# A change to a kernel

A Trainium2 kernel in raw Bass. Each change is traced through the code before it is run; then its result is given, and at the end why.

## The inputs

From the reference program:

~~~python
kernel_name = 'mk_seq_preln_d1_jaxref_r8_788ef5'
~~~

The reference program's inputs, by name, type and shape:

~~~text
L0_attn_x: float32 [16, 256, 256]
L0_attn_wq: float32 [256, 256]
L0_attn_wk: float32 [256, 256]
L0_attn_wv: float32 [256, 256]
L0_attn_wo: float32 [256, 256]
L0_ffn_gate_cp: float32 [2033]
L0_ffn_up_cp: float32 [2033]
L0_ffn_down_cp: float32 [2033]
~~~

## The kernel

This version passes the check below. Parts that the changes do not touch are left out, as marked.

~~~python
from contextlib import ExitStack
import numpy as np
import concourse.bass as bass
from concourse import mybir
F32 = mybir.dt.float32
F32R = mybir.dt.float32r
BF16 = mybir.dt.bfloat16
ALU = mybir.AluOpType
ACT = mybir.ActivationFunctionType
AX = mybir.AxisListType
B, S, D = 16, 256, 256
H, DH = 16, 16
INTER = 1024
WINDOW = 32
AHEAD = WINDOW // 2
EPS = 1e-5
SCALE = DH ** -0.5
NEG = -1e30
SEQS = 2
T = SEQS * S
TURNS = B // SEQS
TT = T // 128
KB = D // 128
IB = INTER // 128
NP = H // 2
NG = H // 4
J1 = 128 - AHEAD
W1 = S - J1
STACK = 64
MROW = 3 * DH
COMPRESSION = 128.9
NW = INTER * D
NC = max(16, int(NW / COMPRESSION))
NI = NC - 1
def spline_grid():
    t = np.linspace(0.0, NC - 1.0, NW, dtype=np.float64)
    i = np.clip(np.floor(t).astype(np.int64), 0, NC - 2)
    f = (t - i).astype(np.float32)
    first = np.searchsorted(i, np.arange(NI))
    return i, f, first, np.append(first[1:], NW) - first
GRID_I, GRID_F, FIRST, COUNT = spline_grid()
LEN = int(COUNT.min())
GI = -(-NI // 128)
assert COUNT.max() == LEN + 1
def fraction_table():
    table = np.zeros((GI * 128, LEN + 1), np.float32)
    for i in range(NI):
        table[i, :COUNT[i]] = GRID_F[FIRST[i]:FIRST[i] + COUNT[i]]
    return np.ascontiguousarray(table.reshape(GI, 128, LEN + 1).transpose(1, 0, 2)).reshape(128, -1)
def spline_runs():
    runs, i = [], 0
    while i < NI:
        n = 1
        while i + n < NI and (i + n) % 128 and FIRST[i + n] - FIRST[i] == LEN * n:
            n += 1
        runs.append((i, n))
        i += n
    return runs
N_S = SEQS * NP * 2
N_G = SEQS * NG
S1_AHEAD = 5
NORM = [("ln1a", 0), ("ln1b", 0), ("ln1a", 1), ("ln1b", 1)]
FRONT = ([("zt", 0), ("zt", 1)]
         + [("qk", i) for i in range(4)] + [("load", s) for s in range(SEQS)]
         + [("s1", i) for i in range(2 * S1_AHEAD)])
LATE = [("ot", 2), ("ot", 3), ("on", 1), ("ln2b", 0), ("xr", 1), ("wo", 2), ("wo", 3), ("z2", 0),
        ("ln2a", 1), ("ln2b", 1), ("z2", 1)]
def order(back, front, norm, early=()):
    early = dict(early)
    def chosen(*steps):
        out = []
        for name in " ".join(steps).split():
            what = name.rstrip("0123456789")
            step = (what.rstrip("_"), int(name[len(what):]))
            if step in LATE or step[0] in ("gua", "gu", "ic", "dna", "dn"):
                there = back
            elif step[0] in ("x", "ln1a", "ln1b"):
                there = norm
            elif step[0] in ("zt", "qk", "load") or (step[0] == "s1" and step[1] < 2 * S1_AHEAD):
                there = front
            else:
                there = True
            out += ([step] if there else []) + early.get(step, [])
        return out
    def pair(k):
        return f"s1_{2 * k} s1_{2 * k + 1}"
    steps = chosen("xr1 ot2 v0", pair(5), "ot3 v1 ln2b0", pair(6), "on1 v2 v3 zt0 wo2 wo3 zt1", pair(7),
                   "qk0 ln2a1 mt0 qk1 ln2b1 z2_0 qk2 z2_1 qk3 x0")
    steps += chosen("gua0 gu0 gua1 gu1 gua2 gu2 ic0 gua3 gu3 gua4 gu4 ic1 gua5 gu5")
    fill = ["gua6 ic2", "gu6", "gua7", "gu7", "gua8 ic3", "gu8", "gua9 gu9", "av0", "gua10 ic4", "gu10", "gua11 gu11",
            "av1", "gua12 ic5", "gu12", "gua13 gu13", "av2"]
    for h in range(NP):
        steps += chosen(f"sc{h}", fill[2 * h], pair(NP + h), fill[2 * h + 1])
    steps += chosen("mt1 load0 gua14 gu14 ic6 av3 gua15 gu15 ic7")
    fill = ["dna0", "ln1a0", "dna1", "ot0 ln1a1", "dn0 ln1b0", "ot1 ln1b1", "dn1", "av4", "dna2", "on0", "dn2", "av5 xr0", "dna3", "dn3",
            "av6", ""]
    for h in range(NP, 2 * NP):
        steps += chosen(f"sc{h}", fill[2 * (h - NP)])
        if h >= 2 * NP - S1_AHEAD:
            steps += chosen(pair(h - 2 * NP + S1_AHEAD))
        steps += chosen(fill[2 * (h - NP) + 1])
    steps += chosen("load1 wo0 av7 wo1 ln2a0")
    return steps + early.get("end", [])
BACK_ONLY = (LATE + [(what, i) for ib in range(IB)
                     for what, i in (("gua", 2 * ib), ("gu", 2 * ib), ("gua", 2 * ib + 1), ("gu", 2 * ib + 1), ("ic", ib))]
             + [(what, j) for j in range(TT) for what in ("dna", "dn")])
def at(turn, each, n):
    t, off = turn
    return t * each + (off * each + n + 1)
def build(nc, x, wqk, wv, wo, points, fractions, ident, identb, upper, out):
    ctx = ExitStack()
    with ctx:
        def sb(name, shape, dt=F32):
            return ctx.enter_context(nc.sbuf_tensor(name, shape, dt))
        def sem(name):
            return ctx.enter_context(nc.semaphore(name))
        qk_scratch = nc.dram_tensor("qk_scratch", (2, SEQS, 2, 2, DH, NP, S), F32, kind="Internal").ap()
        w_scratch = nc.dram_tensor("w_scratch", (3, NW), F32, kind="Internal").ap()
        ID = sb("ID", [128, 128])
        IDB = sb("IDB", [128, 128], BF16)
        UP = sb("UP", [128, 128], BF16)
        WQKh = sb("WQKh", [128, KB, 2 * D], F32R)
        WQKl = sb("WQKl", [128, KB, 2 * D], F32R)
        WV = sb("WV", [128, KB, 2 * D], F32R)
        WO = sb("WO", [128, KB, 2 * D], F32R)
        WGUh = sb("WGUh", [128, 2, KB, INTER], F32R)
        WGUl = sb("WGUl", [128, 2, KB, INTER], F32R)
        WD = sb("WD", [128, IB, 2 * D], F32R)
        X = sb("X", [128, TT, D])
        X1 = sb("X1", [128, TT, D])
        Z = sb("Z", [128, TT, D])
        ST, MV, VE, RSTD = ([sb(f"{n}{i}", [128, TT] + w) for i in range(2)]
                            for n, w in (("ST", [6]), ("MV", [2]), ("VE", []), ("RSTD", [])))
        HALF = sb("HALF", [128, SEQS])
        ZT = sb("ZT", [128, 2, KB, T], F32R)
        YT = sb("YT", [128, 2, KB, T], F32R)
        QKE = sb("QKE", [128, 2, T], F32R)
        QM = sb("QM", [128, NP, 2, T], F32R)
        KS = sb("KS", [128, NP, T], F32R)
        V = sb("V", [128, TT, H, 2, DH])
        M = sb("M", [128, SEQS, 2, H])
        P0 = sb("P0", [128, 2, 4, S])
        P1 = sb("P1", [128, 2, 4, W1])
        OT = sb("OT", [128, NG, S])
        R = sb("R", [128, H])
        VC = sb("VC", [128, D])
        MT = VC[0:H, :]
        QK_OUT = [i.rearrange("p j d -> p (j d)").rearrange("p (a t) -> p a t", a=2).bitcast(F32R)
                  for i in (P0[:, 0, :, :], P0[:, 1, :, :], QKE[:, :, :], X[:, :, :])]
        with ExitStack() as early:
            FR = early.enter_context(nc.sbuf_tensor("FR", [128, GI, LEN + 1], F32))
            SW = early.enter_context(nc.sbuf_tensor("SW", [128, 3, GI, LEN + 1], F32))
            CP = early.enter_context(nc.sbuf_tensor("CP", [128, 3, 4, GI], F32))
            CO = early.enter_context(nc.sbuf_tensor("CO", [128, 3, 3, GI], F32))
            CT = early.enter_context(nc.sbuf_tensor("CT", [128, 3, GI], F32))
        WN = SW[:, :, :, :].rearrange("p m g s -> p (m g s)")[:, 0:3 * 2 * INTER].rearrange(
            "p (m c) -> p m c", m=3)
        GU = sb("GU", [128, 2, T])
        IN = sb("IN", [128, IB, 2, T], F32R)
        RAW = P0[:, :, :, :].rearrange("p a b c -> p (a b c)")
        bank = [ctx.enter_context(nc.psum_tensor(f"bank{i}", [128, 512], F32)) for i in range(8)]
        S_BANK = bank[0:2]
        AV_BANK = bank[2]
        TURN_BANK = bank[3]
        LIN_BANK = bank[4:8]
        TURN_KT = TURN_BANK[:].rearrange("p (k t) -> p k t", k=KB)
        const_loaded, raw_loaded, points_loaded, w_stored, wn_loaded = map(sem, (
            "const_loaded", "raw_loaded", "points_loaded", "w_stored", "wn_loaded"))
        x_loaded = sem("x_loaded")
        xr_loaded, m_loaded, y_stored, qm_loaded, ks_loaded, zero_loaded = (
            [sem(f"{n}{s}") for s in range(SEQS)]
            for n in ("xr_loaded", "m_loaded", "y_stored", "qm_loaded", "ks_loaded", "zero_loaded"))
        qk_stored = [sem(f"qk_stored{n}") for n in range(4)]
        filled, raw_high, raw_low, coef_done, affine_done, cubic_done, spline_done, wt_done, wt_high, wt_low = map(
            sem, ("filled", "raw_high", "raw_low", "coef_done", "affine_done", "cubic_done", "spline_done",
                  "wt_done", "wt_high", "wt_low"))
        z_turned, qk_done, v_prod, s1_done, mt_turned, st_done, av_done, o_turned, on_turned, wo_prod = map(sem, (
            "z_turned", "qk_done", "v_prod", "s1_done", "mt_turned", "st_done", "av_done", "o_turned",
            "on_turned", "wo_prod"))
        z2_turned, gu_prod, dn_prod = map(sem, ("z2_turned", "gu_prod", "dn_prod"))
        z_high, qk_high, v_half, exp_done, ot_done, on_high, z2_high, tanh_done, in_high = map(
            sem, ("z_high", "qk_high", "v_half", "exp_done", "ot_done", "on_high", "z2_high",
                  "tanh_done", "in_high"))
        step_done, z_low, qk_split, v_done, max_done, mt_done, o_done, on_low, x1_done, z2_low = map(sem, (
            "step_done", "z_low", "qk_split", "v_done", "max_done", "mt_done", "o_done", "on_low", "x1_done",
            "z2_low"))
        gate_done, up_done, y_done, bn_on = map(sem, ("gate_done", "up_done", "y_done", "bn_on"))
        var_done, rstd_done, rows_done = ([sem(f"{n}{i}") for i in range(2)] for n in ("var", "rstd", "rows"))
        sel_done, in_low, pool_on = map(sem, ("sel_done", "in_low", "pool_on"))
        loop_sems = [x_loaded,
                     z_turned, qk_done, v_prod, s1_done, mt_turned, st_done, av_done, o_turned, on_turned,
                     wo_prod, z2_turned, gu_prod, dn_prod, z_high, qk_high, v_half, exp_done, ot_done, on_high,
                     z2_high, tanh_done, in_high, step_done, z_low, qk_split, v_done,
                     max_done, mt_done, o_done, on_low, x1_done, z2_low, gate_done, up_done, y_done, sel_done,
                     in_low] + var_done + rstd_done + rows_done + xr_loaded + m_loaded + y_stored + qk_stored
        loop_sems += qm_loaded + ks_loaded + zero_loaded
        DMA = 16
        N_QS, N_QM, N_ZERO, N_M = 2 * SEQS * DMA, 4 * DMA, 2 * DMA, 2 * DMA
        runs = spline_runs()
        extra = [int(i) for i in np.nonzero(COUNT == LEN + 1)[0]]
        W_PIECES = [(i, n, 0, LEN) for i, n in runs] + [(i, 1, LEN, 1) for i in extra]
        W_CHUNK = 6
        N_CHUNKS = -(-len(W_PIECES) // W_CHUNK)
        stores = [("ws", i) for i in range(N_CHUNKS)]
        EARLY = {("v", 3): [("sd", 2), ("sb", 2)], ("mt", 0): stores[0:1],
                 ("sc", 1): stores[1:2], ("sc", 3): stores[2:3], ("sc", 5): stores[3:4], ("sc", 6): stores[4:5],
                 ("sc", 8): stores[5:6], ("sc", 9): stores[6:7], ("sc", 10): stores[7:] + [("wl", 0)],
                 "end": [("wt", u) for u in range(12)]}
        LOADS = [("raw", 0)] + NORM
        STARTUP = (FRONT + [("x", 0)] + NORM
                   + [("co", 0), ("sa", 0), ("sa", 1), ("sa", 2), ("sd", 0), ("sb", 0), ("sd", 1), ("sb", 1)])
        FIRST_TURN = order(False, True, True, EARLY)
        MIDDLE_TURN = order(True, True, True)
        LAST_FRONT = order(True, True, False)
        LAST_TURN = order(True, False, False)
        def values(tile, h):
            return V[:, tile, h, :, :].rearrange("p a c -> p (a c)")
        def spline_bank(u):
            b = LIN_BANK[u % 4][:, :]
            return b if u < 8 else b.rearrange("p (a n) -> p a n", a=2)
        def spline_part(u, part):
            if u < 8:
                m, kb, half = u // 4, u // 2 % 2, u % 2
                return (WGUh, WGUl)[part][:, m, kb, half * 512:(half + 1) * 512]
            ib = 2 * (u - 8)
            return WD[:, ib:ib + 2, part * D:(part + 1) * D]
        def seq(buf, part, s):
            return buf[:, part, :, s * S:(s + 1) * S]
        def raw(i, n):
            return RAW[:, i * KB * D:(i + n) * KB * D].rearrange("p (k c) -> p k c", k=KB)
        def run(eng, turn):
            turn(LOADS, None, None, None, (0, 0))
            turn(STARTUP, None, None, (0, 0), (0, 1))
            turn(FIRST_TURN, None, (0, 0), (0, 1), (0, 2))
            with eng.Fori(1, TURNS - 2) as t:
                turn(MIDDLE_TURN, (t, -1), (t, 0), (t, 1), (t, 2))
            turn(LAST_FRONT, (TURNS - 3, 0), (TURNS - 2, 0), (TURNS - 1, 0), None)
            turn(LAST_TURN, (TURNS - 2, 0), (TURNS - 1, 0), None, None)
            turn(BACK_ONLY, (TURNS - 1, 0), None, None, None)
        block = ctx.enter_context(nc.Block())
        @block.sync
        def _(sp):
            def rows_of(dram, turn, s=None):
                t, off = turn
                first, n = (0, T) if s is None else (s * S, S)
                if isinstance(t, int):
                    a = (t + off) * T + first
                    v = dram[a:a + n, :]
                else:
                    v = dram[bass.ds(t * T + (off * T + first), n), :]
                return v.rearrange("(j p) d -> p j d", p=128)
            def turn(steps, b, m, f, g):
                for what, n in steps:
                    c = b if (what, n) in LATE else m
                    if what == "raw":
                        sp.dma_start(X[:], rows_of(x, (0, 0))).then_inc(x_loaded, DMA)
                        for dst, src in ((ID, ident), (IDB, identb), (UP, upper)):
                            sp.dma_start(dst[:], src).then_inc(const_loaded, DMA)
                        for i, k, w in ((0, 2, wqk), (2, 1, wv), (3, 1, wo)):
                            sp.dma_start(raw(i, k), w.rearrange("(k p) c -> p k c", p=128)).then_inc(raw_loaded, DMA)
                        sp.dma_start(CP[:], points.rearrange("p (m k g) -> p m k g", m=3, k=4)).then_inc(points_loaded, DMA)
                        sp.dma_start(FR[:], fractions.rearrange("p (g s) -> p g s", g=GI)).then_inc(points_loaded, DMA)
                    elif what == "x":
                        sp.wait_ge(qk_stored[3], at(g, N_QS, 0))
                        sp.dma_start(X[:], rows_of(x, g)).then_inc(x_loaded, DMA)
                    elif what == "mt":
                        sp.wait_ge(mt_done, at(m, SEQS, n + 1))
                        for a in range(2):
                            r = STACK * a + MROW
                            sp.dma_start(QM[r:r + 1, :, a, n * S:(n + 1) * S].bitcast(F32),
                                         MT[a * NP:(a + 1) * NP, :]).then_inc(m_loaded[n], DMA)
                    elif what == "qk":
                        sp.wait_ge(qk_split, at(f, 4, n + 1))
                        w, half = divmod(n, 2)
                        for s in range(SEQS):
                            for part in range(2):
                                sp.dma_start(qk_scratch[w, s, part, :, :, half * 4:half * 4 + 4, :].rearrange(
                                    "a d p t -> p (a d) t"), QK_OUT[n][:, part, s * S:(s + 1) * S].bitcast(F32)
                                ).then_inc(qk_stored[n], DMA)
                    elif what == "load":
                        if m is not None:
                            sp.wait_ge(st_done, at(m, N_S, (n + 1) * 2 * NP))
                        else:
                            sp.wait_ge(filled, 3)
                        tokens = slice(n * S, (n + 1) * S)
                        for a in range(2):
                            r, z = STACK * a + MROW, STACK * (1 - a)
                            sp.dma_start(QM[r:r + 1, :, a, tokens].bitcast(F32),
                                         QM[z:z + 1, :, a, tokens].bitcast(F32)).then_inc(zero_loaded[n], DMA)
                        if n == 0:
                            for i in range(4):
                                sp.wait_ge(qk_stored[i], at(f, N_QS, N_QS))
                        for a in range(2):
                            r = STACK * a
                            q, k = qk_scratch[0, n, :, a], qk_scratch[1, n, :, a]
                            sp.dma_start(QM[r:r + 2 * DH, :, a, tokens].bitcast(F32), q).then_inc(qm_loaded[n], DMA)
                            sp.dma_start(QM[r + 2 * DH:r + 3 * DH, :, a, tokens].bitcast(F32), q[0]).then_inc(qm_loaded[n], DMA)
                            sp.dma_start(KS[r:r + DH, :, tokens].bitcast(F32), k[0]).then_inc(ks_loaded[n], DMA)
                            sp.dma_start(KS[r + DH:r + 3 * DH, :, tokens].bitcast(F32), k).then_inc(ks_loaded[n], DMA)
                    elif what == "dn" and n % 2:
                        s = n // 2
                        sp.wait_ge(y_done, at(b, TT, n + 1))
                        sp.dma_start(rows_of(out, b, s), X1[:, 2 * s:2 * s + 2, :]).then_inc(y_stored[s], DMA)
                    elif what == "xr":
                        if n == 1:
                            sp.wait_ge(y_stored[n], at(c, DMA, 0))
                        elif b is not None:
                            sp.wait_ge(y_stored[n], at(b, DMA, DMA))
                        sp.dma_start(X1[:, 2 * n:2 * n + 2, :], rows_of(x, c, n)).then_inc(xr_loaded[n], DMA)
                    elif what == "ws":
                        if n == 0:
                            sp.wait_ge(spline_done, 3)
                        for i, k, a, w in W_PIECES[n * W_CHUNK:(n + 1) * W_CHUNK]:
                            column, p = divmod(i, 128)
                            c = int(FIRST[i]) + a
                            sp.dma_start(w_scratch[:, c:c + k * w].rearrange("m (p s) -> p m s", s=w),
                                         SW[p:p + k, :, column, a:a + w], allow_slow_non_contiguous=w == 1).then_inc(w_stored, DMA)
                    elif what == "wl":
                        sp.wait_ge(w_stored, DMA * len(W_PIECES))
                        for i, w in enumerate((D, D, INTER)):
                            sp.dma_start(WN[:, i, :].rearrange("p (o c) -> p o c", c=w),
                                         w_scratch[i, :].rearrange("(o p c) -> p o c", p=128, c=w)).then_inc(wn_loaded, DMA)
            for i in loop_sems:
                sp.sem_inc(i, 1)
            run(sp, turn)
            for s in range(SEQS):
                sp.wait_ge(y_stored[s], 1 + DMA * TURNS)
        @block.gpsimd
        def _(pool):
            nc.gpsimd.memset(HALF[:], -0.5).then_inc(filled, 1)
            nc.gpsimd.memset(QM[:].bitcast(F32), 0.0).then_inc(filled, 1)
            pool.wait_ge(filled, 2)
            nc.gpsimd.memset(KS[32:64, :, :].bitcast(F32), 1.0).then_inc(filled, 1)
            pool.wait_ge(filled, 3)
            nc.gpsimd.memset(KS[96:128, :, :].bitcast(F32), 1.0).then_inc(filled, 1)
            pool.wait_ge(filled, 4)
            nc.gpsimd.memset(V[:, :, :, 1, :], 1.0).then_inc(filled, 1)
            def turn(steps, b, m, f, g):
                for what, n in steps:
                    c = b if (what, n) in LATE else m
                    if what in ("ln1a", "ln2a"):
                        i, own = (0, g) if what == "ln1a" else (1, c)
                        j = slice(2 * n, 2 * n + 2)
                        pool.wait_ge(var_done[i], at(own, SEQS, n + 1))
                        nc.gpsimd.tensor_tensor(RSTD[i][:, j], VE[i][:, j], HALF[:], ALU.pow).then_inc(rstd_done[i], 1)
                    elif what == "sc" and n % 2:
                        k = n // 2 % 2
                        pool.wait_ge(exp_done, at(m, N_S, 2 * (n + 1)))
                        pool.sem_inc(pool_on, 1)
                        nc.gpsimd.affine_select(out=P0[:, k, :, 0:J1], in_=P0[:, k, :, 0:J1], pattern=[[0, 4], [1, J1]],
                                                compare_op=ALU.is_ge, fill=0.0, base=AHEAD,
                                                channel_multiplier=-1).then_inc(sel_done, 1)
                        nc.gpsimd.affine_select(out=P1[:, k, :, 0:128], in_=P1[:, k, :, 0:128], pattern=[[0, 4], [1, 128]],
                                                compare_op=ALU.is_ge, fill=0.0, base=J1 + AHEAD - 128,
                                                channel_multiplier=-1).then_inc(sel_done, 1)
                    elif what == "ic":
                        pool.wait_ge(in_high, at(b, IB, n + 1))
                        nc.gpsimd.tensor_tensor(IN[:, n, 1, :], GU[:, n % 2, :], IN[:, n, 0, :].bitcast(F32),
                                                ALU.subtract).then_inc(in_low, 1)
            run(pool, turn)
        @block.scalar
        def _(act):
            copy = lambda dst, src: nc.scalar.activation(dst, src, ACT.Copy)
            def turn(steps, b, m, f, g):
                for what, n in steps:
                    c = b if (what, n) in LATE else m
                    if what == "raw":
                        act.wait_ge(raw_loaded, 3 * DMA)
                        copy(WQKh[:], raw(0, 2)).then_inc(raw_high, 1)
                        copy(WV[:, :, 0:D], raw(2, 1)).then_inc(raw_high, 1)
                        copy(WO[:, :, 0:D], raw(3, 1)).then_inc(raw_high, 1)
                    elif what == "sa":
                        if n == 0:
                            act.wait_ge(points_loaded, 2 * DMA)
                            act.wait_ge(coef_done, 8)
                        for k in range(GI):
                            i = nc.scalar.activation(SW[:, n, k, :], FR[:, k, :], ACT.Identity,
                                                     bias=CO[:, n, 1, k:k + 1], scale=CO[:, n, 2, k:k + 1])
                        i.then_inc(affine_done, 1)
                    elif what == "sb":
                        act.wait_ge(cubic_done, 2 * n + 2)
                        for k in range(GI):
                            p = CP[:, n, 1, k:k + 1] if n < 2 else CT[:, n, k:k + 1]
                            i = nc.scalar.activation(SW[:, n, k, :], SW[:, n, k, :], ACT.Identity, bias=p,
                                                     scale=0.5 if n < 2 else 0.25)
                        i.then_inc(spline_done, 1)
                    elif what == "wt":
                        act.wait_ge(wt_done, n + 1)
                        copy(spline_part(n, 0), spline_bank(n)).then_inc(wt_high, 1)
                    elif what == "zt":
# ... lines 391 to 393 left out
                        copy(seq(ZT, 0, n), TURN_KT).then_inc(z_high, 1)
                    elif what == "qk":
                        act.wait_ge(qk_done, at(f, 4, n + 1))
                        if n == 2:
# ... lines 398 to 446 left out
        def _(dve):
# ... lines 448 to 451 left out
            def low(dst, src, high):
                return tt(dst, src, high.bitcast(F32), ALU.subtract)
            def turn(steps, b, m, f, g):
                whole = steps is not MIDDLE_TURN
                step = [0]
                def own(i):
                    step[0] += 1
                    i.then_inc(step_done, 1)
                    if whole:
                        dve.wait_ge(step_done, 1 + base[0] + step[0])
                    else:
                        dve.wait_ge(step_done, f[0] * N_STEP + (1 + base[0] - N_STEP + step[0]))
                def coef(i):
                    coefs[0] += 1
                    i.then_inc(coef_done, 1)
                    dve.wait_ge(coef_done, coefs[0])
                def cubic(i):
                    cubics[0] += 1
                    i.then_inc(cubic_done, 1)
                    dve.wait_ge(cubic_done, cubics[0])
                def residual(j, done):
                    own(tt(X1[:, j, :], X1[:, j, :], LIN_BANK[j][:, D:2 * D], ALU.add))
                    tt(X1[:, j, :], X1[:, j, :], LIN_BANK[j][:, 0:D], ALU.add).then_inc(done, 1)
                for what, n in steps:
                    c = b if (what, n) in LATE else m
                    if what == "raw":
                        dve.wait_ge(raw_high, 3)
                        low(WQKl[:], raw(0, 2), WQKh[:]).then_inc(raw_low, 1)
                        low(WV[:, :, D:2 * D], raw(2, 1), WV[:, :, 0:D]).then_inc(raw_low, 1)
                        low(WO[:, :, D:2 * D], raw(3, 1), WO[:, :, 0:D]).then_inc(raw_low, 1)
                    elif what == "co":
                        dve.wait_ge(points_loaded, 2 * DMA)
                        p0, p1, p2, p3 = (CP[:, :, i, :] for i in range(4))
                        a1, a2, a3 = (CO[:, :, i, :] for i in range(3))
                        coef(tt(a1, p2, p0, ALU.subtract))
# ... lines 487 to 492 left out
                        coef(ts(CT[:], p1, 0.5, None, ALU.mult))
                    elif what == "sd":
                        dve.wait_ge(affine_done, n + 1)
                        cubic(tt(SW[:, n], SW[:, n], FR[:], ALU.mult))
                        for k in range(GI):
                            i = stt(out=SW[:, n, k, :], in0=SW[:, n, k, :], scalar=CO[:, n, 0, k:k + 1],
                                    in1=FR[:, k, :], op0=ALU.add, op1=ALU.mult)
                        cubic(i)
                    elif what == "wt":
                        dve.wait_ge(wt_high, n + 1)
                        low(spline_part(n, 1), spline_bank(n), spline_part(n, 0)).then_inc(wt_low, 1)
                    elif what in ("ln1a", "ln2a"):
                        i, src = (0, X) if what == "ln1a" else (1, X1)
                        if what == "ln1a":
                            if n == 0:
                                dve.wait_ge(x_loaded, at(g, DMA, DMA))
                        else:
                            dve.wait_ge(x1_done, at(c, TT, 2 * n + 2))
                        js = (2 * n, 2 * n + 1)
                        for j in js:
# ... lines 513 to 529 left out
                    elif what == "qk":
                        dve.wait_ge(qk_high, at(f, 4, n + 1))
                        low(QK_OUT[n][:, 1, :], LIN_BANK[n][:], QK_OUT[n][:, 0, :]).then_inc(qk_split, 1)
                    elif what == "v":
                        dve.wait_ge(v_half, at(m, TT, n + 1))
# ... lines 535 to 564 left out
                    elif what == "wo":
                        if n % 2 == 0:
                            dve.wait_ge(xr_loaded[n // 2], at(c, DMA, DMA))
                        dve.wait_ge(wo_prod, at(c, TT, n + 1))
                        residual(n, x1_done)
# ... lines 570 to 582 left out
                    elif what == "dn":
                        dve.wait_ge(dn_prod, at(b, TT, n + 1))
                        if n == 0:
                            dve.wait_ge(x1_done, at(b, TT, TT))
                        residual(n, y_done)
                if whole:
# ... lines 589 to 593 left out
            N_STEP = 2 * SEQS + 2 * SEQS + TT + TT + TT
            run(dve, turn)
        @block.tensor
        def _(pe):
            mm = nc.tensor.matmul
            turn_to = nc.tensor.transpose
            def turn_rows(src, s, done):
                for k in range(KB):
                    for it in range(2):
                        i = turn_to(TURN_BANK[:, k * S + it * 128:k * S + (it + 1) * 128],
                                    src[:, 2 * s + it, k * 128:(k + 1) * 128], ID[:])
                i.then_inc(done, 1)
            def columns(b, part, wh, wl, act, done):
                for kb in part:
                    mm(b[:], wh[:, kb], act[:, 0, kb, :], start=kb == 0, stop=False)
                    mm(b[:], wh[:, kb], act[:, 1, kb, :], start=False, stop=False)
                    i = mm(b[:], wl[:, kb], act[:, 0, kb, :], start=False, stop=kb == KB - 1)
                if part[-1] == KB - 1:
                    i.then_inc(done, 1)
            def rows(b, blocks, part, act, w, done=None):
                for k in part:
                    if k < blocks - 1:
                        mm(b[:], act(k, 0), w[:, k, :], start=k == 0, stop=False, skip_group_check=True)
                    mm(b[:, 0:D], act(k, 1), w[:, k, 0:D], start=False, stop=False, skip_group_check=True)
                if part[-1] == blocks - 1:
                    mm(b[:], act(k, 0), w[:, k, :], start=False, stop=True, skip_group_check=True).then_inc(done, 1)
            def turn(steps, b, m, f, g):
                for what, n in steps:
                    c = b if (what, n) in LATE else m
                    if what == "raw":
                        pe.wait_ge(const_loaded, 3 * DMA)
                    elif what == "zt":
                        pe.wait_ge(rows_done[0], at(f, TT, 2 * n + 2))
# ... lines 627 to 633 left out
                    elif what == "qk":
# ... lines 635 to 637 left out
                        if n >= 2 and b is not None:
                            pe.wait_ge(x1_done, at(b, TT, n + 1))
                        elif m is not None and n == 0:
                            pe.wait_ge(v_done, at(m, TT, TT))
                        cols = slice(n * 128, (n + 1) * 128)
                        columns(LIN_BANK[n], range(KB), WQKh[:, :, cols], WQKl[:, :, cols], ZT, qk_done)
                    elif what == "v":
                        if b is None:
                            pe.wait_ge(qk_split, at(m, 4, (n + 2) % 4 + 1))
                        elif n == 0:
                            pe.wait_ge(x1_done, at(b, TT, 2))
                        rows(LIN_BANK[(n + 2) % 4], KB, range(KB), lambda k, part: ZT[:, part, k, n * 128:(n + 1) * 128], WV, v_prod)
                    elif what == "s1":
# ... lines 651 to 658 left out
                        if n < 2 * S1_AHEAD and m is not None:
                            pe.wait_ge(exp_done, at(m, N_S, N_S - 2 * S1_AHEAD + n + 1))
                        elif 2 <= n < 2 * NP:
                            pe.wait_ge(max_done, at(own_turn, N_S, n - 1))
# ... lines 663 to 685 left out
                    elif what == "sc":
# ... lines 687 to 689 left out
                        for jt in range(2):
# ... lines 691 to 694 left out
                            elif f is not None and n > 2 * NP - S1_AHEAD:
                                pe.wait_ge(max_done, at(f, N_S, u - 1 - N_S + 2 * S1_AHEAD))
                            else:
                                pe.wait_ge(exp_done, at(m, N_S, u - 1))
                            mm(S_BANK[jt][:, 0:2 * w], KS[:, p, s * S + jt * 128:s * S + jt * 128 + 128],
                               QM[:, p, :, s * S + (S - w):s * S + S], start=True, stop=True).then_inc(st_done, 1)
                    elif what == "av":
                        if n == 0:
                            pe.wait_ge(filled, 5)
                            pe.wait_ge(v_done, at(m, TT, TT))
                        pe.wait_ge(sel_done, at(m, 2 * N_G, 2 * n + 2))
# ... lines 706 to 727 left out
                    elif what == "wo":
                        if n % 2 == 0:
                            pe.wait_ge(on_low, at(c, SEQS, n // 2 + 1))
                        if n >= 2 and m is not None:
                            pe.wait_ge(v_done, at(m, TT, n - 1))
                        elif n >= 2:
                            pe.wait_ge(y_done, at((c[0] - 1, c[1]), TT, n + 1))
                        elif b is not None:
                            pe.wait_ge(y_done, at(b, TT, n + 1))
                        else:
                            pe.wait_ge(qk_split, at(f, 4, n + 1))
                        rows(LIN_BANK[n], KB, range(KB), lambda k, part: YT[:, part, k, n * 128:(n + 1) * 128], WO, wo_prod)
                    elif what == "z2":
                        pe.wait_ge(rows_done[1], at(c, TT, 2 * n + 2))
                        if n == 0 and m is not None:
                            pe.wait_ge(mt_done, at(m, SEQS, 1))
                        elif n == 0:
                            pe.wait_ge(on_low, at(c, SEQS, SEQS))
                        else:
                            pe.wait_ge(z2_low, at(c, SEQS, 1))
                        turn_rows(Z, n, z2_turned)
                    elif what in ("gua", "gu"):
                        if n == 0:
                            pe.wait_ge(z2_low, at(b, SEQS, SEQS))
                        if what == "gua" and n >= 4:
                            pe.wait_ge((gate_done, up_done)[n % 2], at(b, IB, n // 2 - 1))
                        elif what == "gua" and f is not None:
                            pe.wait_ge(qk_split, at(f, 4, n + 1))
                        elif what == "gua" and n == 0:
                            pe.wait_ge(x1_done, at(b, TT, TT))
                            if m is not None:
                                pe.wait_ge(v_done, at(m, TT, TT))
                        cols = slice(n // 2 * 128, (n // 2 + 1) * 128)
# ... lines 761 to 764 left out
                            pe.wait_ge((gate_done, up_done)[n % 2], at(b, IB, IB - 1 + n // 2))
                        if n == 0:
                            pe.wait_ge(in_low, at(b, IB, IB // 2 if what == "dna" else IB))
                        rows(LIN_BANK[n], IB, range(IB // 2) if what == "dna" else range(IB // 2, IB),
                             lambda k, part: IN[:, k, part, n * 128:(n + 1) * 128], WD, dn_prod)
                    elif what == "wt":
                        if n == 0:
                            pe.wait_ge(wn_loaded, 3 * DMA)
                            pe.wait_ge(qk_split, at(f, 4, 4))
                            pe.wait_ge(x1_done, at(m, TT, 2))
                        elif n >= 4:
                            pe.wait_ge(wt_low, n - 3)
                        for q in range(4):
                            if n < 8:
                                w, kb, ob = n // 4, n // 2 % 2, n % 2 * 4 + q
                                src = WN[:, w, ob * D + kb * 128:ob * D + kb * 128 + 128]
                            else:
                                ib, hb = 2 * (n - 8) + q // 2, q % 2
                                src = WN[:, 2, hb * INTER + ib * 128:hb * INTER + ib * 128 + 128]
                            i = turn_to(LIN_BANK[n % 4][:, q * 128:(q + 1) * 128], src, ID[:])
                        i.then_inc(wt_done, 1)
                        if n == 11:
                            pe.wait_ge(wt_low, 12)
            run(pe, turn)
def kernel(L0_attn_x, L0_attn_wq, L0_attn_wk, L0_attn_wv, L0_attn_wo, L0_ffn_gate_cp, L0_ffn_up_cp,
           L0_ffn_down_cp):
    import ml_dtypes
    import concourse.bacc as bacc
    from concourse.bass_utils import run_bass_kernel_spmd
    def windows(cp):
        cp = np.asarray(cp)
        at = np.clip(np.arange(GI * 128)[None, :] + np.arange(-1, 3)[:, None], 0, NC - 1)
        return cp[at].reshape(4, GI, 128)
    points = np.stack([windows(c) for c in (L0_ffn_gate_cp, L0_ffn_up_cp, L0_ffn_down_cp)])
    arrays = {
        "x": np.asarray(L0_attn_x).reshape(B * S, D),
        "wqk": np.concatenate([np.asarray(L0_attn_wq).T, np.asarray(L0_attn_wk).T], axis=1),
        "wv": np.asarray(L0_attn_wv).T,
        "wo": np.asarray(L0_attn_wo).T,
        "points": points.transpose(3, 0, 1, 2).reshape(128, -1),
        "fractions": fraction_table(),
        "ident": np.eye(128, dtype=np.float32),
        "identb": np.eye(128, dtype=ml_dtypes.bfloat16),
        "upper": (np.triu(np.ones((128, 128)), 1) * NEG).astype(ml_dtypes.bfloat16),
    }
    arrays = {k: np.ascontiguousarray(v) for k, v in arrays.items()}
    nc = bacc.Bacc("TRN2", target_bir_lowering=False, num_devices=1)
    args = [nc.dram_tensor(k, v.shape, mybir.dt.from_np(v.dtype), kind="ExternalInput").ap()
            for k, v in arrays.items()]
    out = nc.dram_tensor("out", (B * S, D), F32, kind="ExternalOutput").ap()
    build(nc, *args, out)
    r = run_bass_kernel_spmd(nc, [arrays], core_ids=[0])
    return r.results[0]["out"].reshape(B, S, D)
~~~

## The check

Each version is built for the chip and then run in the instruction-level simulator with its race detector on. The run must end, and the outputs must be finite and agree with the reference within bounds. A version can fail by a data race, a semaphore race, a deadlock, NaN or inf, wrong values, a read of memory that it has not written, or a refusal by the build. The simulator fills memory that was never written with NaN and refuses most reads of bytes that still belong to an earlier tile.

## Change 1, to the kernel above

~~~diff
--- before.py
+++ after.py
@@ -61,8 +61,7 @@
 S1_AHEAD = 5
 NORM = [("ln1a", 0), ("ln1b", 0), ("ln1a", 1), ("ln1b", 1)]
 FRONT = ([("zt", 0), ("zt", 1)]
-         + [("qk", i) for i in range(4)] + [("load", s) for s in range(SEQS)]
-         + [("s1", i) for i in range(2 * S1_AHEAD)])
+         + [("qk", i) for i in range(4)] + [("load", s) for s in range(SEQS)])
 LATE = [("ot", 2), ("ot", 3), ("on", 1), ("ln2b", 0), ("xr", 1), ("wo", 2), ("wo", 3), ("z2", 0),
         ("ln2a", 1), ("ln2b", 1), ("z2", 1)]
 def order(back, front, norm, early=()):
@@ -202,13 +201,11 @@
         W_CHUNK = 6
         N_CHUNKS = -(-len(W_PIECES) // W_CHUNK)
         stores = [("ws", i) for i in range(N_CHUNKS)]
-        EARLY = {("v", 3): [("sd", 2), ("sb", 2)], ("mt", 0): stores[0:1],
-                 ("sc", 1): stores[1:2], ("sc", 3): stores[2:3], ("sc", 5): stores[3:4], ("sc", 6): stores[4:5],
-                 ("sc", 8): stores[5:6], ("sc", 9): stores[6:7], ("sc", 10): stores[7:] + [("wl", 0)],
-                 "end": [("wt", u) for u in range(12)]}
-        LOADS = [("raw", 0)] + NORM
-        STARTUP = (FRONT + [("x", 0)] + NORM
-                   + [("co", 0), ("sa", 0), ("sa", 1), ("sa", 2), ("sd", 0), ("sb", 0), ("sd", 1), ("sb", 1)])
+        first = [("s1", i) for i in range(2 * S1_AHEAD)]
+        LOADS = [("raw", 0)] + NORM + [("fill", 0), ("split", 0)]
+        STARTUP = (FRONT + [("x", 0), ("co", 0), ("sa", 0), ("sa", 1), ("sd", 0), ("sd", 1), ("sa", 2), ("sb", 0), ("sb", 1)]
+                   + first[:4] + [("sd", 2), ("sb", 2)] + stores + [("wl", 0)] + first[4:] + NORM)
+        EARLY = {"end": [("wt", u) for u in range(12)]}
         FIRST_TURN = order(False, True, True, EARLY)
         MIDDLE_TURN = order(True, True, True)
         LAST_FRONT = order(True, True, False)
@@ -307,19 +304,6 @@
                         elif b is not None:
                             sp.wait_ge(y_stored[n], at(b, DMA, DMA))
                         sp.dma_start(X1[:, 2 * n:2 * n + 2, :], rows_of(x, c, n)).then_inc(xr_loaded[n], DMA)
-                    elif what == "ws":
-                        if n == 0:
-                            sp.wait_ge(spline_done, 3)
-                        for i, k, a, w in W_PIECES[n * W_CHUNK:(n + 1) * W_CHUNK]:
-                            column, p = divmod(i, 128)
-                            c = int(FIRST[i]) + a
-                            sp.dma_start(w_scratch[:, c:c + k * w].rearrange("m (p s) -> p m s", s=w),
-                                         SW[p:p + k, :, column, a:a + w], allow_slow_non_contiguous=w == 1).then_inc(w_stored, DMA)
-                    elif what == "wl":
-                        sp.wait_ge(w_stored, DMA * len(W_PIECES))
-                        for i, w in enumerate((D, D, INTER)):
-                            sp.dma_start(WN[:, i, :].rearrange("p (o c) -> p o c", c=w),
-                                         w_scratch[i, :].rearrange("(o p c) -> p o c", p=128, c=w)).then_inc(wn_loaded, DMA)
             for i in loop_sems:
                 sp.sem_inc(i, 1)
             run(sp, turn)
@@ -328,13 +312,6 @@
         @block.gpsimd
         def _(pool):
             nc.gpsimd.memset(HALF[:], -0.5).then_inc(filled, 1)
-            nc.gpsimd.memset(QM[:].bitcast(F32), 0.0).then_inc(filled, 1)
-            pool.wait_ge(filled, 2)
-            nc.gpsimd.memset(KS[32:64, :, :].bitcast(F32), 1.0).then_inc(filled, 1)
-            pool.wait_ge(filled, 3)
-            nc.gpsimd.memset(KS[96:128, :, :].bitcast(F32), 1.0).then_inc(filled, 1)
-            pool.wait_ge(filled, 4)
-            nc.gpsimd.memset(V[:, :, :, 1, :], 1.0).then_inc(filled, 1)
             def turn(steps, b, m, f, g):
                 for what, n in steps:
                     c = b if (what, n) in LATE else m
@@ -353,6 +330,27 @@
                         nc.gpsimd.affine_select(out=P1[:, k, :, 0:128], in_=P1[:, k, :, 0:128], pattern=[[0, 4], [1, 128]],
                                                 compare_op=ALU.is_ge, fill=0.0, base=J1 + AHEAD - 128,
                                                 channel_multiplier=-1).then_inc(sel_done, 1)
+                    elif what == "fill":
+                        nc.gpsimd.memset(QM[:].bitcast(F32), 0.0).then_inc(filled, 1)
+                        pool.wait_ge(filled, 2)
+                        nc.gpsimd.memset(KS[32:64, :, :].bitcast(F32), 1.0).then_inc(filled, 1)
+                        pool.wait_ge(filled, 3)
+                        nc.gpsimd.memset(KS[96:128, :, :].bitcast(F32), 1.0).then_inc(filled, 1)
+                        pool.wait_ge(filled, 4)
+                        nc.gpsimd.memset(V[:, :, :, 1, :], 1.0).then_inc(filled, 1)
+                    elif what == "ws":
+                        if n == 0:
+                            pool.wait_ge(spline_done, 3)
+                        for i, k, a, w in W_PIECES[n * W_CHUNK:(n + 1) * W_CHUNK]:
+                            column, p = divmod(i, 128)
+                            c = int(FIRST[i]) + a
+                            pool.dma_start(w_scratch[:, c:c + k * w].rearrange("m (p s) -> p m s", s=w),
+                                         SW[p:p + k, :, column, a:a + w], allow_slow_non_contiguous=w == 1).then_inc(w_stored, DMA)
+                    elif what == "wl":
+                        pool.wait_ge(w_stored, DMA * len(W_PIECES))
+                        for i, w in enumerate((D, D, INTER)):
+                            pool.dma_start(WN[:, i, :].rearrange("p (o c) -> p o c", c=w),
+                                         w_scratch[i, :].rearrange("(o p c) -> p o c", p=128, c=w)).then_inc(wn_loaded, DMA)
                     elif what == "ic":
                         pool.wait_ge(in_high, at(b, IB, n + 1))
                         nc.gpsimd.tensor_tensor(IN[:, n, 1, :], GU[:, n % 2, :], IN[:, n, 0, :].bitcast(F32),
@@ -364,7 +362,7 @@
             def turn(steps, b, m, f, g):
                 for what, n in steps:
                     c = b if (what, n) in LATE else m
-                    if what == "raw":
+                    if what == "split":
                         act.wait_ge(raw_loaded, 3 * DMA)
                         copy(WQKh[:], raw(0, 2)).then_inc(raw_high, 1)
                         copy(WV[:, :, 0:D], raw(2, 1)).then_inc(raw_high, 1)
@@ -474,7 +472,7 @@
                     tt(X1[:, j, :], X1[:, j, :], LIN_BANK[j][:, 0:D], ALU.add).then_inc(done, 1)
                 for what, n in steps:
                     c = b if (what, n) in LATE else m
-                    if what == "raw":
+                    if what == "split":
                         dve.wait_ge(raw_high, 3)
                         low(WQKl[:], raw(0, 2), WQKh[:]).then_inc(raw_low, 1)
                         low(WV[:, :, D:2 * D], raw(2, 1), WV[:, :, 0:D]).then_inc(raw_low, 1)
~~~

### Trace

1. The hunks, in order.
 - `FRONT` loses its ten `s1` steps.
 - `EARLY` keeps only its `"end"` entry. `LOADS` becomes `raw`, `NORM`, `fill`, `split`. `STARTUP` is reordered and takes in all of `sd`/`sb` 2, `stores`, `wl` and the `s1` steps, with `NORM` last.
 - SP loses `ws` and `wl` (`SW`, `w_scratch`, `WN`; `w_stored`, `wn_loaded`).
 - Pool's preamble keeps only the `HALF` memset. The `QM`, `KS` and `V` memsets and the `filled` waits leave it.
 - Pool gains `fill`, `ws` and `wl` as steps of `turn`.
 - ACT and DVE rename their `raw` step to `split` (`WQKh`, `WV`, `WO`, `WQKl`, with `RAW` over `P0`).

2. `FRONT` and `STARTUP`: are the ten `s1` steps still there, in order? `first[:4]` and `first[4:]` are both in `STARTUP`. `FRONT` is used nowhere else, and `order` has its own `s1` pairs. The relative order of steps 0 to 9 is unchanged, so PE's `max_done` waits (`at(own_turn, N_S, n - 1)`) still see DVE's `s1` steps in sequence. They close.

3. The spline chain.
 - DVE runs `co0, sd0, sd1`, four `s1`, then `sd2`. ACT runs `sa0, sa1, sa2, sb0, sb1`, then `sb2`.
 - `sd n` waits `affine_done` n+1: 1, 2, 3. None of these needs an `sb`, so no cycle forms.
 - Each `sd` adds 2 to `cubic_done`, in order 0, 1, 2, and `sb n` waits `2 * n + 2`: 2, 4, 6. The counts fit.
 - `sa2` writes `SW[:, 2]` while `sd0` and `sd1` work on other `m` slices, so nothing overlaps.
 - `spline_done` reaches 3 after `sb2`. ACT's completion count is unambiguous because only `sb` increments it.

4. The stores on Pool.
 - `pool.wait_ge(spline_done, 3)` precedes the first store, and `w_stored` waits for `DMA * len(W_PIECES)`, the total of all increments on it. The Trainium skill's DMA page says that only the full count means that all data landed, and the full count is what is awaited.
 - `wl` then overwrites `SW` through `WN` after every store has read it.
 - Is a plain DMA legal from GpSimd? The same page gives SWDGE plain copies. There is no transpose and no cast (F32 to F32).
 - PE's `wt` waits `wn_loaded, 3 * DMA`, again the whole count. `GU` and `IN` overlay that space, but no back step runs before `MIDDLE_TURN`. This closes.

5. Could Pool hold up a cycle? Pool blocks in `ws` until `sb2`. `sb2` needs `sd2` and DVE's four `s1` steps, which come before Pool's second `NORM` on every engine. Pool has no work for `s1` in the printed branches. DVE's final `NORM` waits for Pool's `rstd_done`, and Pool reaches it after its DMAs. No cycle appears in the printed lines.

6. `split` after `NORM` on ACT and DVE.
 - `NORM` uses `X` and the statistics. `split` uses `P0` and the weights.
 - ACT's `qk` later writes `QK_OUT[0]` over `P0` after `qk_done`. That is ordered after the DVE `low` reads if PE waits for `raw_low` first. Those PE lines (635 to 637) are left out and not touched. Nothing in the move weakens that wait.

7. The preamble's removal. Old Pool order: `HALF`, `QM`, wait 2, `KS[32:64]`, wait 3, `KS[96:128]`, wait 4, `V`, then `ln1a`. Every `rstd_done` increment therefore came after `filled` was seen at 4. New order: `HALF`, then `ln1a0`, `ln1a1` from `NORM`, then `fill`. At least two things leaned on that prefix.

8. First: who orders `HALF`?
 - `nc.gpsimd.memset(HALF[:], -0.5).then_inc(filled, 1)` is the writer. `tensor_tensor(RSTD[i][:, j], VE[i][:, j], HALF[:], ALU.pow)` is the reader.
 - The only wait in front of the reader is `var_done[i]`, which DVE raises from `X`. `pool.wait_ge(filled, 2)` now comes later.
 - Both instructions are on Pool and on the same partitions, so the same Q7 core serves each share. The GPSIMD page warns that consecutive Pool instructions are no barrier between different cores; it does not say whether a same-core read after write is safe without a wait. This is a suspicion, not certain.

9. Second: the fourth memset against the loads.
 - `nc.gpsimd.memset(KS[96:128, :, :].bitcast(F32), 1.0)` raises `filled` to 4.
 - SP's first `load` has `m is None`, so it waits `sp.wait_ge(filled, 3)`. That proves `HALF`, `QM` and `KS[32:64]`, but not `KS[96:128]`.
 - For a = 1, r = 64: `sp.dma_start(KS[r + DH:r + 3 * DH, :, tokens]...)` writes partitions 80 to 111. Partitions 96 to 111 lie inside the memset.
 - Does another wait cover it? For n = 0 SP waits `qk_stored[i]` for all four. Backwards: `qk_stored` follows `qk_split`, `qk_high`, `qk_done`, then the `ZT` halves, `z_turned`, `rows_done[0]` and `rstd_done[0]`. `rstd_done[0]` now comes from `ln1a`, which Pool issues before `fill`. The weight branch goes through `raw_low`, `raw_high` and `raw_loaded`, none of which touches Pool.
 - In the passing order `rstd_done` stood behind `pool.wait_ge(filled, 4)`, so this path did order the two. The move cuts it.

10. Does a left-out line restore it? The `zt` and `qk` lines are partly left out, but the hunks do not touch them. Outside Pool, the printed waits on `filled` are 3 in `load` and 5 in `av`; `av` comes later. A PE wait inside `s1` would come after the load and would not hold the DMA back. On the printed lines, nothing orders the memset of partitions 96 to 111 with the DMA write to them.

11. What would follow? If the memset lands late, 1.0 replaces the loaded keys on partitions 96 to 111. The chain through `qk` is long, so the memset usually finishes first and the values may be right, yet the order is accidental. `V`'s memset covers only `V[:, :, :, 1, :]`, and `av` waits `filled, 5`, so that one holds.

12. Weighing. The spline move, the Pool DMAs and the `split` move close. The unordered pair `KS[96:128]` memset and `KS[80:112]` load exists on every schedule, as `filled` 3 precedes the memset's completion. The unwaited `HALF` read is a second candidate, and it would be met earlier if the detector treats Pool as unordered with itself. Both are of the same kind, so the forecast is that the race detector reports a data race.

Verdict before the run: it fails with a data race (chance of passing: 15 in 100).

### Result

The version failed with a data race.

~~~text
RaceCondition: Single-core race (core 0)
READ(HALF) without proper synchronization with prior op WRITE(HALF) which is Pool instruction #5, but this READ is only synchronized with Pool instructions through #4.
Prior Instruction I-437 :  PL Memset out=[dt.float32@HALF_set:[[2, 128], [1, 2]]] mode=Const constant=3204448256  update:S[filled]++1
Current Instruction I-439 :  PL TensorTensor wait:S[var0]>=2 out=[dt.float32@RSTD0_set:[[4, 128], [1, 2]]] in=[dt.float32@VE0_set:[[4, 128], [1, 2]], dt.float32@HALF_set:[[2, 128], [1, 2]]] op=AluOpType.pow  update:S[rstd0]++1
~~~

## Trying a fix

Step 8: `HALF` memset I-437, Pool #5, raises `filled`; its reader, the `ALU.pow` I-439, waits only `var0` >= 2, which covers Pool through #4. A Pool wait for `filled` 1 must precede `ln1a`. Step 9's `KS[96:128]` slip needs SP's `load` to wait for 4.

~~~diff
--- before.py
+++ after.py
@@ -279,5 +279,5 @@
                             sp.wait_ge(st_done, at(m, N_S, (n + 1) * 2 * NP))
                         else:
-                            sp.wait_ge(filled, 3)
+                                sp.wait_ge(filled, 4)
                         tokens = slice(n * S, (n + 1) * S)
                         for a in range(2):
@@ -313,4 +313,5 @@
         def _(pool):
             nc.gpsimd.memset(HALF[:], -0.5).then_inc(filled, 1)
+            pool.wait_ge(filled, 1)
             def turn(steps, b, m, f, g):
                 for what, n in steps:
~~~

The first Pool wait puts the `HALF` memset before both users of it. SP's wait for 4 orders the `KS[96:128]` memset before the loads, and through `ks_loaded` likely before PE's reads. The count 4 is exact, since the fifth memset follows Pool's own wait for 4. Nothing before `fill` needs SP's loads, so no cycle forms. The remaining risk is a hidden fault in the Pool stores or in left-out lines. Chance of passing: 83 in 100.

The patched version passed the check.

The run confirms that both patched lines together pass; the patched version was not run on a chip. The wait on `filled` 1 cures the reported fault with a real completion order. The wait on `filled` 4 mends the `KS[96:128]` pair by the printed counts, but no run tested that hunk alone. The change stays whole; Pool gives up only starting past its first memset before that memset has completed.

## Why change 1 failed

A Pool instruction that reads what an earlier Pool instruction wrote needs a wait from which the writer's completion follows, or an explicit drain; program order on the same queue does not count as one. The rule is the race detector's, as its message applies it. In the kernel above, `pool.wait_ge(filled, 2)` and the waits for 3 and 4 stood before any turn. `LOADS` now places `fill` after `NORM`.

On a chip the outcome is unclear. Both operands start at the same partition, so one core handles each share. The Trainium skill's GPSIMD page warns of a different core's writes, and says that a core starts the next instruction when its share is finished.

The trace in hindsight. The actual cause was reached in steps 7 and 8, but step 12 ranked it second, behind the `KS[96:128]` pair; hence a partial find. Step 8 called it "a suspicion, not certain", and the result settles that the checker asks for a completion wait even between two instructions of Pool.

The partitions 80 to 111 in step 9 and the `filled` counts recount correctly.

Steps 5, 6, 9 and 10 lean on left-out lines for `rstd_done`, `raw_low` and the `zt` and `qk` branches. The other candidate, `sp.wait_ge(filled, 3)`, was in the version that failed, but the message names only the `HALF` pair, so that run does not settle it. The patched version waits for `filled` 4, which includes the memset of `KS[96:128]`; its pass does not show whether the detector would have reported the wait for 3.

To carry over. When memsets or waits move from an engine's preamble into a later step, list each access that relied on that prefix and check that a wait, its own or one earlier in its chain, still orders it after the writer's completion, including readers on the same Pool queue.
